# A change to a kernel

A Trainium2 kernel in raw Bass. Each change is traced through the code before it is run; then its result is given, and at the end why.

## The inputs

The reference program's inputs, by name, type and shape:

~~~text
L0_attn_a_x: float32 [4, 1024, 128]
L0_attn_a_w_wave: float32 [128, 24]
L0_attn_a_b_wave: float32 [24]
L0_attn_a_w_query: float32 [128, 128]
L0_attn_a_b_query: float32 [128]
L0_attn_a_key_weight: float32 [16]
L0_attn_a_w_se1: float32 [128, 32]
L0_attn_a_b_se1: float32 [32]
L0_attn_a_w_se2: float32 [32, 128]
L0_attn_a_b_se2: float32 [128]
L0_attn_a_w_out: float32 [128, 128]
L0_attn_b_W_in: float32 [128, 512]
L0_attn_b_W_A: float32 [256, 16]
L0_attn_b_W_B: float32 [256, 16]
L0_attn_b_W_C: float32 [256, 16]
L0_attn_b_W_out: float32 [256, 128]
L0_attn_b_norm_w: float32 [256]
L0_ffn_ln1_g: float32 [128]
L0_ffn_ln1_b: float32 [128]
L0_ffn_w_qkv: float32 [128, 384]
L0_ffn_b_qkv: float32 [384]
L0_ffn_w_o: float32 [128, 128]
L0_ffn_b_o: float32 [128]
L0_ffn_ln2_g: float32 [128]
L0_ffn_ln2_b: float32 [128]
L0_ffn_gate_w: float32 [128, 8]
L0_ffn_gate_b: float32 [8]
L0_ffn_W1: float32 [8, 128, 512]
L0_ffn_b1: float32 [8, 512]
L0_ffn_W2: float32 [8, 512, 128]
L0_ffn_b2: float32 [8, 128]
L1_attn_a_norm_w: float32 [128]
L1_attn_a_skip_w: float32 [256, 128]
L1_attn_a_in_w: float32 [256, 128]
L1_attn_a_conv_w: float32 [256, 4]
L1_attn_a_conv_b: float32 [256]
L1_attn_a_wd1: float32 [64, 256]
L1_attn_a_wd2: float32 [256, 64]
L1_attn_a_wd2_b: float32 [256]
L1_attn_a_wb: float32 [16, 256]
L1_attn_a_wc: float32 [16, 256]
L1_attn_a_A_log: float32 [256, 16]
L1_attn_a_W_D: float32 [256]
L1_attn_a_out_w: float32 [128, 256]
L1_attn_b_norm_w: float32 [128]
L1_attn_b_norm_b: float32 [128]
L1_attn_b_in_w: float32 [512, 128]
L1_attn_b_in_b: float32 [512]
L1_attn_b_conv_w: float32 [256, 1, 4]
L1_attn_b_conv_b: float32 [256]
L1_attn_b_xproj_w: float32 [33, 256]
L1_attn_b_A_log: float32 [16]
L1_attn_b_D: float32 [256]
L1_attn_b_out_w: float32 [128, 256]
L1_attn_b_out_b: float32 [128]
L1_ffn_gate_w: float32 [128, 8]
L1_ffn_gate_b: float32 [8]
L1_ffn_sw1: float32 [1, 128, 256]
L1_ffn_sb1: float32 [1, 256]
L1_ffn_sw2: float32 [1, 128, 128]
L1_ffn_sb2: float32 [1, 128]
L1_ffn_rw1: float32 [8, 128, 256]
L1_ffn_rb1: float32 [8, 256]
L1_ffn_rw2: float32 [8, 128, 128]
L1_ffn_rb2: float32 [8, 128]
L2_attn_a_attention_mask: int32 [4, 256]
L2_attn_a_ln_attn_g: float32 [128]
L2_attn_a_ln_attn_b: float32 [128]
L2_attn_a_Wq: float32 [128, 128]
L2_attn_a_bq: float32 [128]
L2_attn_a_Wk: float32 [128, 128]
L2_attn_a_bk: float32 [128]
L2_attn_a_Wv: float32 [128, 128]
L2_attn_a_bv: float32 [128]
L2_attn_a_ln_conv_g: float32 [128]
L2_attn_a_ln_conv_b: float32 [128]
L2_attn_a_conv_w: float32 [128, 32, 4]
L2_attn_a_conv_b: float32 [128]
L2_attn_a_ln_boom_g: float32 [128]
L2_attn_a_ln_boom_b: float32 [128]
L2_attn_a_Wb: float32 [512, 128]
L2_attn_a_bb: float32 [512]
L2_attn_a_Wu: float32 [128, 512]
L2_attn_a_bu: float32 [128]
L2_attn_b_W_qkv: float32 [384, 128]
L2_attn_b_b_qkv: float32 [384]
L2_attn_b_W_out: float32 [128, 128]
L2_attn_b_b_out: float32 [128]
L2_ffn_router_weight: float32 [16, 128]
L2_ffn_e_bias: float32 [16]
L2_ffn_gate_w: float32 [16, 64, 128]
L2_ffn_up_w: float32 [16, 64, 128]
L2_ffn_down_w: float32 [16, 128, 64]
L2_ffn_sh_gate_w: float32 [128, 128]
L2_ffn_sh_up_w: float32 [128, 128]
L2_ffn_sh_down_w: float32 [128, 128]
L3_attn_a_g_ln: float32 [128]
L3_attn_a_Wq: float32 [128, 128]
L3_attn_a_Wkv: float32 [128, 256]
L3_attn_a_Wo: float32 [128, 128]
L3_attn_b_Wq: float32 [128, 128]
L3_attn_b_Wk: float32 [128, 128]
L3_attn_b_Wv: float32 [128, 128]
L3_attn_b_Wo: float32 [128, 128]
L3_attn_b_Wg: float32 [16, 128]
L3_attn_b_bg: float32 [16]
L3_ffn_Wr: float32 [128, 32]
L3_ffn_br: float32 [32]
L3_ffn_Wg_s: float32 [128, 64]
L3_ffn_bg_s: float32 [64]
L3_ffn_Wu_s: float32 [128, 64]
L3_ffn_bu_s: float32 [64]
L3_ffn_Wd_s: float32 [64, 128]
L3_ffn_bd_s: float32 [128]
L3_ffn_Wg: float32 [32, 128, 64]
L3_ffn_bg: float32 [32, 64]
L3_ffn_Wu: float32 [32, 128, 64]
L3_ffn_bu: float32 [32, 64]
L3_ffn_Wd: float32 [32, 64, 128]
L3_ffn_bd: float32 [32, 128]
~~~

## The kernel

This version passes the check below. Parts that the changes do not touch are left out, as marked.

~~~python
from collections import namedtuple
from contextlib import ExitStack
import concourse.bass as bass
from concourse import mybir
F32 = mybir.dt.float32
BF16 = mybir.dt.bfloat16
I32 = mybir.dt.int32
U32 = mybir.dt.uint32
ALU = mybir.AluOpType
ACT = mybir.ActivationFunctionType
AX = mybir.AxisListType
BATCH, SEQ, C = 4, 1024, 128
TOKENS = BATCH * SEQ
TB = 512
# ... lines 15 to 22 left out
def norm(nc, name, src, dst, eps, center=True, gain=None, shift=None):
    nt = len(src)
    with ExitStack() as ctx:
# ... lines 26 to 66 left out
        def _(act):
# ... lines 68 to 71 left out
            with act.Fori(0, NTB // 2) as i:
# ... lines 73 to 80 left out
                for j in range(2):
                    act.wait_ge(s.var, i * 2 + j + 1)
                    act.wait_ge(s.rstd_ready, i * 2 + j + 1)
                    nc.scalar.activation(std[:, j, :], var_ps[:, j, :], ACT.Sqrt,
                                         bias=eps_col[:]).then_inc(s.std_ready, 1)
                if n_par:
                    for j in range(2):
# ... lines 88 to 90 left out
                        for t in range(nt):
                            nc.scalar.activation(dst[t][:, tok], dst[t][:, tok], ACT.Identity,
                                                 scale=par[:, 0, t:t + 1] if gain is not None else 1.0,
                                                 bias=par[:, 1, t:t + 1] if shift is not None else 0.0)
# ... lines 95 to 122 left out
def moe(nc, name, kind, h, x, w):
    cfg = MOE[kind]
    E, F, shared, glu = cfg["E"], cfg["F"], cfg["shared"], cfg["glu"]
    n_routed = E * F // 128
    tiles = ([-1] if shared else []) + list(range(n_routed))
    NT = len(tiles)
# ... lines 129 to 131 left out
    with ExitStack() as ctx:
# ... lines 133 to 217 left out
        def _(pe):
            pe.wait_ge(s.consts, CONSTS)
            pe.wait_ge(s.loads, 16 * len(loads))
            with pe.Fori(0, NTB) as b:
# ... lines 222 to 227 left out
                def project(n):
                    t = tiles[n]
                    rows = shared if t < 0 else 128
                    pe.wait_ge(s.gated_ready, b * NT + n + 1)
                    nc.tensor.matmul(gate_ps[0:rows, n % 2, :], sa[:] if t < 0 else wa[:, t, :], hb[:],
                                     start=True, stop=True).then_inc(s.gate, 1)
                    if glu:
                        pe.wait_ge(s.hid1_ready, b * NT + n + 1)
                        nc.tensor.matmul(up_ps[0:rows, n % 2, :], sbb[:] if t < 0 else wb[:, t, :], hb[:],
                                         start=True, stop=True).then_inc(s.up, 1)
# ... lines 238 to 243 left out
                def down(n):
# ... lines 245 to 247 left out
                    last = n == NT - 1
# ... lines 249 to 270 left out
        def _(act):
# ... lines 272 to 275 left out
            with act.Fori(0, NTB) as b:
                act.wait_ge(s.out_read, b + 1)
                nc.scalar.activation(hb[:], h[:, bass.ds(b * TB, TB)], ACT.Copy).then_inc(s.copied, 1)
                def gate(n):
# ... lines 280 to 283 left out
                    bias = 0.0
                    if t < 0 and shared_bias:
                        bias = bsa[0:rows, :]
                    elif t >= 0 and has_bias:
                        bias = ba[:, t:t + 1]
                    nc.scalar.activation(gated[0:rows, n % 2, :], gate_ps[0:rows, n % 2, :],
                                         ACT.Silu if glu else ACT.Relu, bias=bias).then_inc(s.gated_ready, 1)
                if kind in ("L0", "L1"):
                    act.wait_ge(s.route, b + 1)
                    nc.scalar.activation(rt[:], lg[:], ACT.Exp).then_inc(s.expd, 1)
# ... lines 294 to 299 left out
                nc.scalar.activation(wT[:], route_ps[0:E, :], ACT.Copy).then_inc(s.wt, 1)
# ... lines 301 to 303 left out
        def _(dve):
# ... lines 305 to 309 left out
            with dve.Fori(0, NTB) as b:
                CH = {"L0": 10, "L1": 9, "L2": 24, "L3": 7}[kind]
                links = [0]
                def link(ins):
                    links[0] += 1
                    ins.then_inc(s.chain, 1)
                    dve.wait_ge(s.chain, b * CH + links[0])
# ... lines 317 to 337 left out
                if kind in ("L0", "L1"):
                    link(add)
                    link(V.tensor_reduce(small[:, 0, :], lg[:], AX.X, ALU.max))
                    tt(lg[:], lg[:], wide(small[:, 0, :]), ALU.subtract).then_inc(s.route, 1)
# ... lines 342 to 354 left out
                elif kind == "L3":
# ... lines 356 to 358 left out
                    for q in range(SUB):
                        last = V.max(top8[:, q, :], rt[:, q, :])
                    link(last)
                    dve.nop(nofuse=True)
                    for q in range(SUB):
                        last = V.match_replace(rw[:, q, :], top8[:, q, :], rt[:, q, :], -1.0)
# ... lines 365 to 396 left out
                for n, t in enumerate(tiles):
# ... lines 398 to 401 left out
                    bias = 0.0
                    if t < 0 and shared_bias:
                        bias = bsb[0:rows, :]
                    elif t >= 0 and has_bias and glu:
                        bias = bb[:, t:t + 1]
                    if t < 0:
                        V.scalar_tensor_tensor(out=hid[0:rows, n % 2, :], in0=up_ps[0:rows, n % 2, :], scalar=bias,
# ... lines 409 to 413 left out
                    if glu:
                        V.scalar_tensor_tensor(out=hid1[:, n % 2, :], in0=up_ps[:, n % 2, :], scalar=bias,
# ... lines 416 to 418 left out
                    routed = n - (1 if shared else 0)
# ... lines 420 to 430 left out
                if shared and w.get("bias_sd") is not None:
# ... lines 432 to 436 left out
HEADS, DH = 16, 8
PARTS = 3
STACK = PARTS * PARTS * DH
MAXROW = 96
NEG = -1.0e30
def attention_inputs(nc, name, h, scratch, v_all, w):
    inter, bias = w["interleaved"], w.get("bq") is not None
    with ExitStack() as ctx:
# ... lines 445 to 447 left out
        v_ps = ctx.enter_context(nc.psum_tensor(f"{name}_v_ps", [128, TB], F32))
# ... lines 449 to 456 left out
        part = [sb(f"part{n}", [128, 2, TB], BF16) for n in range(PARTS)]
# ... lines 458 to 460 left out
        if bias:
            loads += [(bqk[:, 0:1], column(w["bq"])), (bqk[:, 1:2], column(w["bk"]))]
            if inter:
# ... lines 464 to 466 left out
        OUT = 16 * 2 * PARTS
        block = ctx.enter_context(nc.Block())
        @block.sync
        def _(sp):
            sp.sem_inc(s.written, 1)
            with nc.allow_non_contiguous_dma("biases, one value per partition"):
                for to, source in loads:
                    sp.dma_start(to, source).then_inc(s.loads, 16)
            with sp.Fori(0, BATCH) as b:
                for j in range(2):
                    for n, ready in enumerate((s.part1, s.part2, s.part3)):
                        sp.wait_ge(ready, b * 2 + j + 2)
                        for z in range(2):
                            if inter:
                                to = scratch[z, n, bass.ds(b * HEADS + j * 8, 8)].rearrange(
                                    "e d (u t) -> (d u) e t", u=16)
                                source = part[n][:, z, :].rearrange("p (e t) -> p e t", e=8)
                            else:
                                to = scratch[z, n, bass.ds(b * HEADS, HEADS)].rearrange(
                                    "e d p -> (e d) p")[:, j * TB:(j + 1) * TB]
                                source = part[n][:, z, :]
                            sp.dma_start(to, source).then_inc(s.written, 16)
            sp.wait_ge(s.written, OUT * NTB + 1)
        @block.gpsimd
        def _(pool):
# ... lines 492 to 494 left out
            with pool.Fori(0, BATCH) as b:
                for j in range(2):
# ... lines 497 to 499 left out
                    nc.gpsimd.tensor_tensor(rest[:], full[:], part[0][:], ALU.subtract).then_inc(s.rest_ready, 1)
# ... lines 501 to 503 left out
                    nc.gpsimd.tensor_tensor(rest2[:], rest[:], part[1][:], ALU.subtract).then_inc(s.rest2_ready, 1)
        @block.tensor
        def _(pe):
            pe.wait_ge(s.loads, 16 * len(loads))
            with pe.Fori(0, BATCH) as b:
                for j in range(2):
# ... lines 510 to 516 left out
                    if inter:
# ... lines 518 to 528 left out
        def _(act):
# ... lines 530 to 532 left out
            with act.Fori(0, BATCH) as b:
                for j in range(2):
                    k = b * 2 + j
                    act.wait_ge(s.v_read, k + 1)
                    nc.scalar.activation(hb[:], h[:, bass.ds(b * SEQ + j * TB, TB)], ACT.Copy).then_inc(s.copied, 1)
# ... lines 538 to 540 left out
                    for z in range(2):
                        a = nc.scalar.activation(full[:, z, :], qk_ps[:, z, :], ACT.Identity,
                                                 bias=bqk[:, z:z + 1] if bias else 0.0)
# ... lines 544 to 546 left out
                    nc.scalar.activation(part[0][:], full[:], ACT.Copy).then_inc(s.part1, 1)
        @block.vector
        def _(dve):
# ... lines 550 to 553 left out
            with dve.Fori(0, BATCH) as b:
                for j in range(2):
                    k = b * 2 + j
                    dve.wait_ge(s.v, k + 1)
                    if inter:
                        to = v_all[:, bass.ds(b * HEADS + j * 8, 8), :, 0:DH]
                        source = v_ps[:].rearrange("p (e k d) -> p e k d", e=8, k=8)
                        more = bv[:, 0:64].rearrange("p (k d) -> p k d", k=8).unsqueeze(1).to_broadcast([128, 8, 8, DH])
                        v = nc.vector.tensor_tensor(to, source, more, ALU.add)
                    else:
                        for q in range(4):
                            to = v_all[:, bass.ds(b * HEADS, HEADS), j * 4 + q, 0:DH]
                            source = v_ps[:, q * 128:(q + 1) * 128].rearrange("p (h d) -> p h d", d=DH)
                            if bias:
                                v = nc.vector.tensor_tensor(to, source, bv[:].rearrange("p (h d) -> p h d", d=DH),
                                                            ALU.add)
                            else:
                                v = nc.vector.tensor_copy(to, source)
# ... lines 572 to 578 left out
def attention(nc, name, scratch, v_all, target, w):
    causal, inter = w["causal"], w["interleaved"]
    GROUPS = BATCH * HEADS // 4
    SCALE = float(DH) ** -0.5
    with ExitStack() as ctx:
# ... lines 584 to 587 left out
        s_ps = ps("s_ps", [128, 2, 2, TB])
        max_ps = ps("max_ps", [128, 2, TB])
        o_ps = ps("o_ps", [128, TB])
        y_ps = ps("y_ps", [128, TB])
        qs = sb("qs", [128, 2, 4, SEQ], BF16)
        ks = sb("ks", [128, 2, 4, SEQ], BF16)
        vg = sb("vg", [128, 2, 4, 8, DH + 1])
        prob = sb("prob", [128, 2, 2, TB])
        halves = sb("halves", [128, 2, 16, 2])
        nmax = sb("nmax", [128, 16])
        nrest = sb("nrest", [128, 16])
        nrest2 = sb("nrest2", [128, 16])
        nparts = sb("nparts", [128, 16, PARTS], BF16)
        wo = sb("wo", [128, 4, 128])
        bo = sb("bo", [128, 1])
        total = sb("total", [128, 128])
        ident_bf = sb("ident_bf", [128, 128], BF16)
        zero_bf = sb("zero_bf", [128, TB], BF16)
        o_sb = sb("o_sb", [128, TB])
        inv = sb("inv", [128, TB])
        on = sb("on", [128, TB])
        mask_k = sb("mask_k", [128, 896], BF16) if causal else None
        mask_q = sb("mask_q", [128, 896], BF16) if causal else None
        s = semaphores(nc, name, "loads consts ones stacks0 stacks1 stack_used mx mx_read chain rows_ps rows vg_ready "
                                 "sc prob_ready pv o_copied sums inv_ready on_ready y y_read zeroed")
        stacks = (s.stacks0, s.stacks1)
        bias = w.get("bo") is not None
        LOADS = 16 * (16 + bias)
        STACKS = 16 * 4 * 6
        def units(half):
            return [(j, p) for j in range(4) for p in range(4) if not (causal and half == 0 and p >= 2)]
# ... lines 619 to 624 stand in the diff
        @block.sync
        def _(sp):
            with nc.allow_non_contiguous_dma("rows of heads of 8"):
                for g in range(4):
                    for j in range(4):
                        r = (4 * g + j) * DH
                        if g == 0 and j == 0:
                            sp.wait_ge(s.zeroed, 3)
                        sp.dma_start(wo[32 * j:32 * j + DH, g, :], w["wo"][r:r + DH, :]).then_inc(s.loads, 16)
                if bias:
                    sp.dma_start(bo[:], column(w["bo"])).then_inc(s.loads, 16)
            sp.sem_inc(s.stack_used, 2)
            with sp.Fori(0, GROUPS // 2) as i:
                for z in range(2):
                    sp.wait_ge(s.stack_used, i * 2 + z + 1)
                    for j in range(4):
                        head = bass.ds(i * 8 + z * 4 + j, 1)
                        for n in range(PARTS):
                            r = n * PARTS * DH
                            sp.dma_start(qs[r:r + 24, z, j, :],
                                         scratch[0, n:n + 1, head].rearrange("n e d p -> (n e) d p").to_broadcast(
                                             [PARTS, DH, SEQ])).then_inc(stacks[z], 16)
                            sp.dma_start(ks[r:r + 24, z, j, :],
                                         scratch[1, :, head].rearrange("n e d p -> (n e) d p")).then_inc(stacks[z], 16)
        @block.gpsimd
        def _(pool):
            pool.memset(wo[:], 0.0).then_inc(s.zeroed, 1)
            pool.memset(qs[:], 0.0).then_inc(s.zeroed, 1)
# ... lines 653 to 657 left out
            if causal:
                pool.memset(mask_k[:], 0.0).then_inc(s.consts, 1)
                pool.memset(mask_q[:], 0.0).then_inc(s.consts, 1)
                n = 5
            pool.wait_ge(s.consts, n)
            pool.affine_select(out=total[:].rearrange("p (j d) -> p j d", j=4), in_=total[:].rearrange(
                "p (j d) -> p j d", j=4), compare_op=ALU.not_equal, fill=1.0, base=-DH,
                pattern=[[-32, 4], [0, 32]], channel_multiplier=1).then_inc(s.consts, 1)
            pool.affine_select(out=ident_bf[:], in_=ident_bf[:], compare_op=ALU.not_equal, fill=1.0, base=0,
                               pattern=[[-1, 128]], channel_multiplier=1).then_inc(s.consts, 1)
            if causal:
                pool.affine_select(out=mask_k[:], in_=mask_k[:], compare_op=ALU.is_ge, fill=NEG, base=-384,
                                   pattern=[[1, 896]], channel_multiplier=-1).then_inc(s.consts, 1)
                pool.affine_select(out=mask_q[:], in_=mask_q[:], compare_op=ALU.is_ge, fill=NEG, base=384,
                                   pattern=[[-1, 896]], channel_multiplier=1).then_inc(s.consts, 1)
            pool.sem_inc(s.vg_ready, 2)
            with pool.Fori(0, GROUPS // 2) as i:
                for z in range(2):
                    pool.wait_ge(s.stack_used, i * 2 + z + 1)
                    nc.gpsimd.tensor_copy(vg[:, z], v_all[:, bass.ds(i * 8 + z * 4, 4)]).then_inc(s.vg_ready, 1)
        CONSTS = 9 if causal else 5
        @block.tensor
        def _(pe):
            pe.wait_ge(s.consts, CONSTS)
            pe.wait_ge(s.ones, 1)
# ... lines 683 to 692 stand in the diff
                    off = (q % 4) * 128
                    nc.tensor.matmul(out, ident_bf[:], mask_q[:, 384 - off:896 - off], start=True, stop=False)
# ... lines 695 to 715 stand in the diff
                    if diagonal:
                        off = (kt % 4) * 128
                        nc.tensor.matmul(s_ps[:, n % 2, e, :], ident_bf[:], mask_k[:, 384 - off:896 - off],
                                         start=True, stop=False)
                    mm = nc.tensor.matmul(s_ps[:, n % 2, e, :], ks[0:MAXROW + PARTS, z, j, kt * 128:(kt + 1) * 128],
# ... lines 721 to 843 stand in the diff
    add = outs[0].get("add", False)
    slots = 4 if n_out % 2 == 0 else 2
    with ExitStack() as ctx:
        def sb(n, shape):
            return ctx.enter_context(nc.sbuf_tensor(f"{name}_{n}", shape, F32))
        out_ps = ctx.enter_context(nc.psum_tensor(f"{name}_ps", [128, slots, TB], F32))
        weights = sb("weights", [128, n_out, nk, 128])
        bias = sb("bias", [128, n_out])
        s = semaphores(nc, name, "loads product taken")
        loads = []
        for n, o in enumerate(outs):
            o["rows"] = o["w"][0].shape[-1]
            for k in range(nk):
                kr = o["w"][k].shape[0]
                loads.append((weights[0:kr, n, k, 0:o["rows"]], o["w"][k]))
            if o.get("bias") is not None:
                loads.append((bias[0:o["rows"], n:n + 1], column(o["bias"])))
        block = ctx.enter_context(nc.Block())
        @block.sync
        def _(sp):
            with nc.allow_non_contiguous_dma("biases, one value per partition"):
                for to, source in loads:
                    sp.dma_start(to, source).then_inc(s.loads, 16)
        @block.tensor
        def _(pe):
            pe.wait_ge(s.loads, 16 * len(loads))
            with pe.Fori(0, BATCH) as b:
                for j in range(2):
                    tok = bass.ds(b * SEQ + j * TB, TB)
                    for n, o in enumerate(outs):
# ... lines 874 to 878 left out
                            mm = nc.tensor.matmul(out_ps[0:o["rows"], m % slots, :],
                                                  weights[0:kr, n, k, 0:o["rows"]], src[k][0:kr, tok],
                                                  start=(k == 0), stop=(k == nk - 1))
                        mm.then_inc(s.product, 1)
        def take(engine, compute):
            engine.sem_inc(s.taken, slots)
            engine.wait_ge(s.loads, 16 * len(loads))
            with engine.Fori(0, BATCH) as b:
                for j in range(2):
                    tok = bass.ds(b * SEQ + j * TB, TB)
                    for n, o in enumerate(outs):
# ... lines 890 to 894 left out
        if add:
            @block.vector
            def _(dve):
                def compute(n, o, dst, ps):
                    if o.get("bias") is None:
                        return nc.vector.tensor_tensor(dst, dst, ps, ALU.add)
                    return nc.vector.scalar_tensor_tensor(out=dst, in0=ps, scalar=bias[0:o["rows"], n:n + 1],
                                                          in1=dst, op0=ALU.add, op1=ALU.add)
                take(dve, compute)
        else:
            @block.scalar
            def _(act):
                def compute(n, o, dst, ps):
                    return nc.scalar.activation(
                        dst, ps, o.get("func", ACT.Identity),
                        bias=bias[0:o["rows"], n:n + 1] if o.get("bias") is not None else 0.0)
                take(act, compute)
    release(nc, s)
def causal_conv(nc, name, tiles, weight, shift):
    nt, taps = len(tiles), 4
    with ExitStack() as ctx:
# ... lines 916 to 920 left out
        s = semaphores(nc, name, "loads first chain summed done")
# ... lines 922 to 928 left out
        def _(act):
            act.wait_ge(s.loads, 32)
            with act.Fori(0, BATCH) as b:
                tok = bass.ds(b * SEQ, SEQ)
                for t in range(nt):
                    nc.scalar.activation(acc[:, t % 2], tiles[t][:, tok], ACT.Identity, bias=bt[:, t:t + 1],
                                         scale=wt[:, t, taps - 1:taps]).then_inc(s.first, 1)
                for t in range(nt):
                    act.wait_ge(s.summed, b * nt + t + 1)
                    act.nop(nofuse=True)
                    nc.scalar.activation(tiles[t][:, tok], acc[:, t % 2], ACT.Silu).then_inc(s.done, 1)
                    act.wait_ge(s.done, b * nt + t + 1)
        @block.vector
        def _(dve):
            dve.wait_ge(s.loads, 32)
            with dve.Fori(0, BATCH) as b:
                for t in range(nt):
                    dve.wait_ge(s.first, b * nt + t + 1)
                    for k in range(1, taps):
# ... lines 948 to 951 left out
                        if k < taps - 1:
                            v.then_inc(s.chain, 1)
                            dve.wait_ge(s.chain, b * (nt * 2) + t * 2 + k)
                    v.then_inc(s.summed, 1)
    release(nc, s)
def pointwise(nc, name, steps):
    s = semaphores(nc, name, "loads step")
    with ExitStack() as ctx:
        scalars, loads = {}, []
        for n, st in enumerate(steps):
# ... lines 962 to 966 left out
        def _(sp):
            with nc.allow_non_contiguous_dma("one value per partition"):
                for to, source in loads:
                    sp.dma_start(to, source).then_inc(s.loads, 16)
        @block.vector
        def _(dve):
            if loads:
                dve.wait_ge(s.loads, 16 * len(loads))
            with dve.Fori(0, BATCH) as b:
                tok = bass.ds(b * SEQ, SEQ)
                for n, st in enumerate(steps):
# ... lines 978 to 986 left out
def grouped_conv(nc, name, h, target, weight, shift):
    with ExitStack() as ctx:
        def sb(n, shape):
            return ctx.enter_context(nc.sbuf_tensor(f"{name}_{n}", shape, F32))
        ps = ctx.enter_context(nc.psum_tensor(f"{name}_ps", [128, 2, TB], F32))
# ... lines 992 to 1007 left out
        def _(pe):
            pe.wait_ge(s.loads, 80)
            with pe.Fori(0, BATCH) as b:
# ... lines 1011 to 1019 left out
        def _(dve):
            dve.sem_inc(s.taken, 2)
            dve.wait_ge(s.loads, 80)
            with dve.Fori(0, BATCH) as b:
                for j in range(2):
                    tok = bass.ds(b * SEQ + j * TB, TB)
                    dve.wait_ge(s.product, b * 2 + j + 1)
                    nc.vector.scalar_tensor_tensor(out=target[:, tok], in0=ps[:, j, :], scalar=bt[:],
                                                   in1=target[:, tok], op0=ALU.add, op1=ALU.add).then_inc(s.taken, 1)
    release(nc, s)
def pooled_mix(nc, name, q, k, v, target):
    with ExitStack() as ctx:
# ... lines 1032 to 1034 left out
        inv = sb("inv", [128, SEQ])
# ... lines 1036 to 1040 left out
        def _(pool):
            pool.iota(count[:], pattern=[[1, SEQ]], base=1, channel_multiplier=0).then_inc(s.consts, 1)
            pool.memset(one[:], 1.0).then_inc(s.consts, 1)
        @block.vector
        def _(dve):
# ... lines 1046 to 1049 left out
            V.reciprocal(inv[:], t1[:]).then_inc(s.setup, 1)
            dve.wait_ge(s.setup, 2)
            with dve.Fori(0, BATCH) as b:
                tok = bass.ds(b * SEQ, SEQ)
                steps = (
                    lambda: V.tensor_tensor_scan(t1[:], one[:], q[:, tok], 0.0, ALU.mult, ALU.add),
                    lambda: V.tensor_tensor(t1[:], t1[:], inv[:], ALU.mult),
                    lambda: V.tensor_tensor(t1[:], t1[:], k[:, tok], ALU.mult),
                    lambda: V.tensor_tensor_scan(t2[:], one[:], t1[:], 0.0, ALU.mult, ALU.add),
                    lambda: V.tensor_tensor(t2[:], t2[:], inv[:], ALU.mult),
                    lambda: V.tensor_tensor(t2[:], t2[:], v[:, tok], ALU.mult),
                    lambda: V.tensor_tensor(target[:, tok], target[:, tok], t2[:], ALU.add),
                )
                for n, step in enumerate(steps):
# ... lines 1064 to 1066 left out
def mean_gate(nc, name, xc, gate, w_c):
    with ExitStack() as ctx:
# ... lines 1069 to 1099 left out
        def _(act):
            act.sem_inc(s.c_ready, 2)
            act.sem_inc(s.g_ready, 2)
            with act.Fori(0, BATCH) as b:
                for j in range(2):
                    act.wait_ge(s.c_product, b * 2 + j + 1)
                    nc.scalar.activation(c[:, j, :], c_ps[:, j, :], ACT.Copy).then_inc(s.c_ready, 1)
# ... lines 1107 to 1111 left out
def selective_scan(nc, name, u, b_rows, c_rows, y, delta=None, a_log=None, decay_rows=None):
    N, NT = 16, 2
    shared_decay = decay_rows is not None
    with ExitStack() as ctx:
# ... lines 1116 to 1118 left out
        y_ps = ctx.enter_context(nc.psum_tensor(f"{name}_y_ps", [128, NT, 2, TB], F32))
# ... lines 1120 to 1125 left out
        hs = sb("hs", [128, SEQ])
        hc = sb("hc", [128, 2, SEQ])
        s = semaphores(nc, name, "loads consts a_step rows rows_read decay_ready bu_ready state hc_ready summed y_read")
# ... lines 1129 to 1152 left out
        def _(pe):
# ... lines 1154 to 1165 left out
            with pe.Fori(0, BATCH) as b:
                repeat(b, 0)
                for n in range(N):
                    if n + 1 < N:
                        repeat(b, n + 1)
                    for t in range(NT):
                        k = n * NT + t
                        pe.wait_ge(s.hc_ready, b * K + k + 3)
                        if n == 0:
                            pe.wait_ge(s.y_read, b * NT + t + 1)
# ... lines 1176 to 1180 left out
        def _(act):
# ... lines 1182 to 1189 left out
            with act.Fori(0, BATCH) as b:
                for n in range(N):
# ... lines 1192 to 1199 left out
                    if not shared_decay:
                        for t in range(NT):
# ... lines 1202 to 1204 left out
                            nc.scalar.activation(decay[:, k % 2], delta[t][:, bass.ds(b * SEQ, SEQ)], ACT.Exp,
                                                 scale=a_col[:, t, n:n + 1]).then_inc(s.decay_ready, 1)
# ... lines 1207 to 1309 left out
def gated_linear_attention(nc, name, q, k, v, gate, y):
    NT = 8
    with ExitStack() as ctx:
# ... lines 1313 to 1315 left out
        y_ps = ctx.enter_context(nc.psum_tensor(f"{name}_y_ps", [128, 2, TB], F32))
# ... lines 1317 to 1435 left out
SUBS = TB // 128
def wave_attention_weights(nc, name, h, rows, attn, index, p):
    WH, H, S = 3 * WAVE_HEADS, WAVE_HEADS, SAMPLES
    with ExitStack() as ctx:
# ... lines 1440 to 1458 left out
        sc = sb("sc", [128, SUBS * H, S])
        first = sb("first", [128, 1])
# ... lines 1461 to 1522 left out
        def _(dve):
# ... lines 1524 to 1536 left out
            with dve.Fori(0, BATCH) as b:
                for j in range(2):
# ... lines 1539 to 1557 left out
                    for f, (scale, shift) in enumerate(((15.0, 1.0), (16.0, 0.0), (9.5, 0.5))):
                        last = V.tensor_scalar(wave_f[:, f], wave_f[:, f], scale, shift, ALU.mult, ALU.add)
# ... lines 1560 to 1583 left out
                    for q in range(SUBS):
                        last = tt(sc[:, q * H:(q + 1) * H, :], rel[:, q].unsqueeze(1).to_broadcast([128, H, S]),
# ... lines 1586 to 1614 left out
def wave_gather(nc, name, rows, attn, index, out):
    NT, H, S = TOKENS // 128, WAVE_HEADS, SAMPLES
# ... lines 1617 to 1685 left out
    s = semaphores(nc, name, "done")
# ... lines 1687 to 1722 left out
def program(nc, a, x_dram, out_dram, stages):
    with ExitStack() as ctx:
# ... lines 1725 to 1732 left out
        scratch = nc.dram_tensor("heads", (2, PARTS, BATCH * HEADS, DH, SEQ), BF16, kind="Internal").ap()
        for n in stages:
            if n in (1, 3):
                p = sub_params(a, "L0_ffn_")
                norm(nc, f"n{n}", [x], [xn], 1e-5)
                with ExitStack() as inner:
                    h = inner.enter_context(nc.sbuf_tensor(f"h{n}", [128, TOKENS], F32))
                    v_all = inner.enter_context(nc.sbuf_tensor(f"v{n}", [128, BATCH * HEADS, 8, DH + 1], F32))
# ... lines 1741 to 1751 left out
            if n == 0:
                p = sub_params(a, "L0_attn_a_")
                norm(nc, f"n{n}", [x], [xn], 1e-5)
                with ExitStack() as inner:
                    tile = lambda m, r=128: inner.enter_context(nc.sbuf_tensor(f"{m}{n}", [r, TOKENS], F32))
                    o = tile("o")
                    rows = nc.dram_tensor("rows", (TOKENS, C), F32, kind="Internal").ap()
# ... lines 1759 to 1789 left out
            if n == 4:
                p = sub_params(a, "L1_attn_a_")
                norm(nc, f"n{n}", [x], [xn], 1e-5)
                with ExitStack() as inner:
# ... lines 1794 to 1804 left out
                    with ExitStack() as rows_ctx:
                        rows = {c: rows_ctx.enter_context(nc.sbuf_tensor(f"rows_{c}{n}", [16, TOKENS], F32))
# ... lines 1807 to 1864 left out
            if n == 10:
                p = sub_params(a, "L2_attn_b_")
                norm(nc, f"n{n}", [x], [xn], 1e-5)
                with ExitStack() as inner:
                    v_all = inner.enter_context(nc.sbuf_tensor(f"v{n}", [128, BATCH * HEADS, 8, DH + 1], F32))
# ... lines 1870 to 1874 left out
            if n == 12:
# ... lines 1876 to 1878 left out
                with ExitStack() as inner:
                    v_all = inner.enter_context(nc.sbuf_tensor(f"v{n}", [128, BATCH * HEADS, 8, DH + 1], F32))
# ... lines 1881 to 1943 left out
~~~

## The check

Each version is built for the chip and then run in the instruction-level simulator with its race detector on. The run must end, and the outputs must be finite and agree with the reference within bounds. A version can fail by a data race, a semaphore race, a deadlock, NaN or inf, wrong values, a read of memory that it has not written, or a refusal by the build. The simulator fills memory that was never written with NaN and refuses most reads of bytes that still belong to an earlier tile.

## Change 1, to the kernel above

~~~diff
--- before.py
+++ after.py
@@ -619,6 +619,10 @@
         def maxima(half):
             return [(j, half * 4 + q, kh) for j in range(4) for q in range(4) for kh in range(2)
                     if not (causal and kh == 1 and half == 0)]
+        def shared(half, n):
+            nm = len(maxima(1 - half))
+            return min(nm, -(-nm * (n + 1) // (len(units(half)) - 4)))
+        SUMS_AT, PROJECT_AT = (1, 4)
         NU = len(units(0)) + len(units(1))
         NM = len(maxima(0)) + len(maxima(1))
         block = ctx.enter_context(nc.Block())
@@ -683,10 +687,10 @@
             pe.wait_ge(s.loads, LOADS)
             nc.tensor.matmul(o_ps[:], zero_bf[:, 0:128], zero_bf[:], start=True, stop=True).then_inc(
                 s.pv, 1)
-            def maximum(i, z, half, n):
+            def maximum(G, z, half, n):
                 j, q, kh = maxima(half)[n]
                 k = n + (len(maxima(0)) if half else 0)
-                pe.wait_ge(s.mx_read, (i * 2 + z) * NM + k + 1)
+                pe.wait_ge(s.mx_read, G * NM + k + 1)
                 out = max_ps[:, n % 2, :]
                 diagonal = causal and kh == q // 4
                 if diagonal:
@@ -695,21 +699,20 @@
                 nc.tensor.matmul(out, qs[0:STACK, z, j, q * 128:(q + 1) * 128],
                                  ks[0:STACK, z, j, kh * TB:(kh + 1) * TB],
                                  start=not diagonal, stop=True).then_inc(s.mx, 1)
-            def turn(i, z, half, j2):
-                k = (i * 2 + z) * 4 + half * 2 + j2
+            def turn(G, half, j2):
                 if j2 == 0:
-                    pe.wait_ge(s.chain, ((i * 2 + z) * 2 + half) * 5 + 5)
-                pe.wait_ge(s.rows, k + 1)
+                    pe.wait_ge(s.chain, (G * 2 + half) * 5 + 5)
+                pe.wait_ge(s.rows, (G * 2 + half) * 2 + j2 + 1)
                 for jj in range(2):
                     for q in range(4):
                         mm = nc.tensor.matmul(max_ps[MAXROW:MAXROW + PARTS, jj, q * 128:(q + 1) * 128],
                                               nparts[:, (j2 * 2 + jj) * 4 + q, :], ident_bf[:],
                                               start=True, stop=True)
                 mm.then_inc(s.rows_ps, 1)
-            def scores(i, z, half, n):
+            def scores(G, z, half, n):
                 j, p = units(half)[n]
                 k = n + (len(units(0)) if half else 0)
-                pe.wait_ge(s.prob_ready, (i * 2 + z) * NU + k + 1)
+                pe.wait_ge(s.prob_ready, G * NU + k + 1)
                 for e in range(2):
                     kt = 2 * p + e
                     diagonal = causal and kt // 4 == half
@@ -721,123 +724,186 @@
                                           qs[0:MAXROW + PARTS, z, j, half * TB:(half + 1) * TB],
                                           start=not diagonal, stop=True)
                 mm.then_inc(s.sc, 1)
-            def values(i, z, half, n):
+            def values(G, z, half, n):
                 j, p = units(half)[n]
                 k = n + (len(units(0)) if half else 0)
-                pe.wait_ge(s.prob_ready, (i * 2 + z) * NU + k + 3)
+                pe.wait_ge(s.prob_ready, G * NU + k + 3)
                 if n == 0:
-                    pe.wait_ge(s.o_copied, (i * 2 + z) * 2 + half + 1)
+                    pe.wait_ge(s.o_copied, G * 2 + half + 1)
                 last_pair = max(pp for jj, pp in units(half) if jj == j)
                 for e in range(2):
                     mm = nc.tensor.matmul(o_ps[32 * j:32 * j + DH + 1, :], vg[:, z, j, 2 * p + e, :],
                                           prob[:, n % 2, e, :], start=(p == 0 and e == 0),
                                           stop=(p == last_pair and e == 1), skip_group_check=True)
                 mm.then_inc(s.pv, 1)
-            def project(i, z, half):
-                k = (i * 2 + z) * 2 + half
-                pe.wait_ge(s.o_copied, k + 2)
-                pe.wait_ge(s.y_read, k + 1)
+            def sums(it):
+                pe.wait_ge(s.o_copied, it + 2)
+                pe.wait_ge(s.y_read, it + 1)
                 nc.tensor.matmul(y_ps[:], total[:], o_sb[:], start=True, stop=True).then_inc(s.sums, 1)
-                pe.wait_ge(s.on_ready, k + 2)
-            def project2(i, z, half, g):
+            def project(it, g):
+                pe.wait_ge(s.on_ready, it + 2)
                 nc.tensor.matmul(y_ps[:], wo[:, g, :], on[:], start=True, stop=True).then_inc(s.y, 1)
-            def maximum_pass(i, z, half):
-                for n in range(len(maxima(half))):
-                    maximum(i, z, half, n)
-                for j2 in range(2):
-                    turn(i, z, half, j2)
-            with pe.Fori(0, GROUPS // 4) as b:
+            def operands(b, g):
+                pe.wait_ge(stacks[g % 2], (b * 2 + g // 2 + 1) * STACKS)
+                pe.wait_ge(s.vg_ready, b * 4 + g + 3)
+            def half_step(b, g, half, first, last):
+                G, z = b * 4 + g, g % 2
+                it = G * 2 + half
+                nu = len(units(half))
+                next_half, next_z, next_G = 1 - half, (z + half) % 2, G + half
+                done = 0
+                pe.wait_ge(s.rows, it * 2 + 2)
+                for n in range(nu):
+                    if n == min(1, nu // 2):
+                        pe.wait_ge(s.rows, it * 2 + 3)
+                    scores(G, z, half, n)
+                    if n >= 1:
+                        values(G, z, half, n - 1)
+                    if n == 1 and not last and half == 1:
+                        operands(b, g + 1)
+                    while not last and done < shared(half, n):
+                        maximum(next_G, next_z, next_half, done)
+                        done += 1
+                    if n == SUMS_AT and not first:
+                        sums(it - 1)
+                    if n == PROJECT_AT and not first:
+                        project(it - 1, g if half else (g + 3) % 4)
+                    if n >= nu - 2 and not last:
+                        turn(next_G, next_half, n - (nu - 2))
+                values(G, z, half, nu - 1)
+                if half == 1:
+                    pe.sem_inc(s.stack_used, 1)
+            operands(0, 0)
+            for n in range(len(maxima(0))):
+                maximum(0, 0, 0, n)
+            for j2 in range(2):
+                turn(0, 0, j2)
+            for g in range(4):
+                for half in range(2):
+                    half_step(0, g, half, first=g + half == 0, last=False)
+            with pe.Fori(1, BATCH - 1) as b:
                 for g in range(4):
-                    i, z = b * 2 + g // 2, g % 2
-                    pe.wait_ge(stacks[z], (i + 1) * STACKS)
-                    pe.wait_ge(s.vg_ready, i * 2 + z + 3)
                     for half in range(2):
-                        maximum_pass(i, z, half)
-                        pe.wait_ge(s.rows, (i * 2 + z) * 4 + half * 2 + 3)
-                        n_units = len(units(half))
-                        for n in range(n_units + 1):
-                            if n < n_units:
-                                scores(i, z, half, n)
-                            if n >= 1:
-                                values(i, z, half, n - 1)
-                        project(i, z, half)
-                        project2(i, z, half, g)
-                    pe.sem_inc(s.stack_used, 1)
+                        half_step(b, g, half, first=False, last=False)
+            for g in range(4):
+                for half in range(2):
+                    half_step(BATCH - 1, g, half, first=False, last=g == 3 and half == 1)
+            sums(GROUPS * 2 - 1)
+            project(GROUPS * 2 - 1, 3)
         @block.scalar
         def _(act):
             act.sem_inc(s.rows, 1)
             act.sem_inc(s.prob_ready, 2)
             act.sem_inc(s.o_copied, 1)
             act.wait_ge(s.consts, CONSTS)
-            with act.Fori(0, GROUPS // 2) as i:
+            def rows(G, z, half, j2):
+                act.wait_ge(s.rows_ps, (G * 2 + half) * 2 + j2 + 1)
+                nc.scalar.activation(qs[MAXROW:MAXROW + PARTS, z, 2 * j2:2 * j2 + 2, half * TB:(half + 1) * TB],
+                                     max_ps[MAXROW:MAXROW + PARTS, :, :], ACT.Copy).then_inc(s.rows, 1)
+            def half_step(G, z, half, last):
+                nu = len(units(half))
+                base = G * NU + (len(units(0)) if half else 0)
+                for n in range(nu):
+                    act.wait_ge(s.sc, base + n + 1)
+                    act.wait_ge(s.pv, base + n)
+                    nc.scalar.activation(prob[:, n % 2], s_ps[:, n % 2], ACT.Exp,
+                                         scale=SCALE).then_inc(s.prob_ready, 1)
+                    if n >= nu - 2 and not last:
+                        rows(G + half, (z + half) % 2, 1 - half, n - (nu - 2))
+                act.wait_ge(s.pv, base + nu + 1)
+                act.wait_ge(s.on_ready, G * 2 + half + 1)
+                nc.scalar.activation(o_sb[:], o_ps[:], ACT.Copy).then_inc(s.o_copied, 1)
+            for j2 in range(2):
+                rows(0, 0, 0, j2)
+            with act.Fori(0, GROUPS // 2 - 1) as i:
                 for z in range(2):
                     for half in range(2):
-                        for j2 in range(2):
-                            act.wait_ge(s.rows_ps, (i * 2 + z) * 4 + half * 2 + j2 + 1)
-                            nc.scalar.activation(
-                                qs[MAXROW:MAXROW + PARTS, z, 2 * j2:2 * j2 + 2, half * TB:(half + 1) * TB],
-                                max_ps[MAXROW:MAXROW + PARTS, :, :], ACT.Copy).then_inc(s.rows, 1)
-                        n_units = len(units(half))
-                        for n in range(n_units):
-                            k = (i * 2 + z) * NU + n + (len(units(0)) if half else 0)
-                            act.wait_ge(s.sc, k + 1)
-                            act.wait_ge(s.pv, k)
-                            nc.scalar.activation(prob[:, n % 2], s_ps[:, n % 2], ACT.Exp,
-                                                 scale=SCALE).then_inc(s.prob_ready, 1)
-                        k = (i * 2 + z) * NU + n_units + (len(units(0)) if half else 0)
-                        act.wait_ge(s.pv, k + 1)
-                        act.wait_ge(s.inv_ready, (i * 2 + z) * 2 + half + 1)
-                        nc.scalar.activation(o_sb[:], o_ps[:], ACT.Copy).then_inc(s.o_copied, 1)
+                        half_step(i * 2 + z, z, half, last=False)
+            for z in range(2):
+                for half in range(2):
+                    half_step(GROUPS - 2 + z, z, half, last=z == 1 and half == 1)
         @block.vector
         def _(dve):
             dve.sem_inc(s.mx_read, 2)
-            dve.sem_inc(s.inv_ready, 1)
             dve.sem_inc(s.on_ready, 1)
             dve.sem_inc(s.y_read, 1)
             dve.wait_ge(s.loads, LOADS)
             V = nc.vector
             dve.wait_ge(s.zeroed, 3)
             V.memset(ks[MAXROW:MAXROW + PARTS], 1.0).then_inc(s.ones, 1)
-            with dve.Fori(0, BATCH) as b:
+            def maximum(G, half, n):
+                j, q, kh = maxima(half)[n]
+                k = G * NM + n + (len(maxima(0)) if half else 0)
+                dve.wait_ge(s.mx, k + 1)
+                V.reduce_max(halves[:, 0, j * 4 + q % 4, kh:kh + 1], max_ps[:, n % 2, :],
+                             AX.X).then_inc(s.mx_read, 1)
+            def split_maxima(G, half):
+                it = G * 2 + half
+                dve.wait_ge(s.mx_read, (G + half) * NM + (0 if half else len(maxima(0))) + 2)
+                hs = halves[:, 0, :, 0:1 if causal and half == 0 else 2]
+                V.tensor_reduce(nmax[:], hs, AX.X, ALU.max, negate=True).then_inc(s.chain, 1)
+                dve.wait_ge(s.chain, it * 5 + 1)
+                V.tensor_copy(nparts[:, :, 0], nmax[:]).then_inc(s.chain, 1)
+                dve.wait_ge(s.chain, it * 5 + 2)
+                V.tensor_tensor(nrest[:], nmax[:], nparts[:, :, 0], ALU.subtract).then_inc(s.chain, 1)
+                dve.wait_ge(s.chain, it * 5 + 3)
+                V.tensor_copy(nparts[:, :, 1], nrest[:]).then_inc(s.chain, 1)
+                dve.wait_ge(s.chain, it * 5 + 4)
+                V.tensor_tensor(nparts[:, :, 2], nrest[:], nparts[:, :, 1], ALU.subtract).then_inc(s.chain, 1)
+            def normalise(it):
+                dve.wait_ge(s.sums, it + 1)
+                V.reciprocal(inv[:], y_ps[:]).then_inc(s.inv_ready, 1)
+                dve.wait_ge(s.inv_ready, it + 1)
+                V.tensor_tensor(on[:], o_sb[:], inv[:], ALU.mult).then_inc(s.on_ready, 1)
+            def add_output(b, g, half):
+                it = (b * 4 + g) * 2 + half
+                dve.wait_ge(s.y, it + 1)
+                if inter:
+                    to = target[:, bass.ds(b * SEQ, SEQ)].rearrange("p (t u) -> p u t", u=16)[
+                        :, 8 * half:8 * half + 8, :]
+                    source = y_ps[:].rearrange("p (u t) -> p u t", u=8)
+                else:
+                    to = target[:, bass.ds(b * SEQ + half * TB, TB)]
+                    source = y_ps[:]
+                if bias and g == 0:
+                    V.scalar_tensor_tensor(out=to, in0=source, scalar=bo[:], in1=to, op0=ALU.add,
+                                           op1=ALU.add).then_inc(s.y_read, 1)
+                else:
+                    V.tensor_tensor(to, to, source, ALU.add).then_inc(s.y_read, 1)
+            def half_step(b, g, half, first, last):
+                G = b * 4 + g
+                it = G * 2 + half
+                done = 0
+                for n in range(len(units(half))):
+                    while not last and done < shared(half, n):
+                        maximum(G + half, 1 - half, done)
+                        done += 1
+                    if n == SUMS_AT and not first:
+                        normalise(it - 1)
+                    if n == PROJECT_AT and not first:
+                        if half:
+                            add_output(b, g, 0)
+                        elif g:
+                            add_output(b, g - 1, 1)
+                        else:
+                            add_output(b - 1, 3, 1)
+                if not last:
+                    split_maxima(G + half, 1 - half)
+            for n in range(len(maxima(0))):
+                maximum(0, 0, n)
+            split_maxima(0, 0)
+            for g in range(4):
+                for half in range(2):
+                    half_step(0, g, half, first=g + half == 0, last=False)
+            with dve.Fori(1, BATCH - 1) as b:
                 for g in range(4):
-                    i, z = b * 2 + g // 2, g % 2
                     for half in range(2):
-                        it = (i * 2 + z) * 2 + half
-                        nm = len(maxima(half))
-                        for n, (j, q, kh) in enumerate(maxima(half)):
-                            k = (i * 2 + z) * NM + n + (len(maxima(0)) if half else 0)
-                            dve.wait_ge(s.mx, k + 1)
-                            V.reduce_max(halves[:, 0, j * 4 + q % 4, kh:kh + 1], max_ps[:, n % 2, :],
-                                         AX.X).then_inc(s.mx_read, 1)
-                        k = (i * 2 + z) * NM + nm + (len(maxima(0)) if half else 0)
-                        dve.wait_ge(s.mx_read, k + 2)
-                        hs = halves[:, 0, :, 0:1 if causal and half == 0 else 2]
-                        V.tensor_reduce(nmax[:], hs, AX.X, ALU.max, negate=True).then_inc(s.chain, 1)
-                        dve.wait_ge(s.chain, it * 5 + 1)
-                        V.tensor_copy(nparts[:, :, 0], nmax[:]).then_inc(s.chain, 1)
-                        dve.wait_ge(s.chain, it * 5 + 2)
-                        V.tensor_tensor(nrest[:], nmax[:], nparts[:, :, 0], ALU.subtract).then_inc(s.chain, 1)
-                        dve.wait_ge(s.chain, it * 5 + 3)
-                        V.tensor_copy(nparts[:, :, 1], nrest[:]).then_inc(s.chain, 1)
-                        dve.wait_ge(s.chain, it * 5 + 4)
-                        V.tensor_tensor(nparts[:, :, 2], nrest[:], nparts[:, :, 1], ALU.subtract).then_inc(s.chain, 1)
-                        dve.wait_ge(s.sums, it + 1)
-                        V.reciprocal(inv[:], y_ps[:]).then_inc(s.inv_ready, 1)
-                        dve.wait_ge(s.inv_ready, it + 2)
-                        V.tensor_tensor(on[:], o_sb[:], inv[:], ALU.mult).then_inc(s.on_ready, 1)
-                        dve.wait_ge(s.y, it + 1)
-                        if inter:
-                            to = target[:, bass.ds(b * SEQ, SEQ)].rearrange("p (t u) -> p u t", u=16)[
-                                :, 8 * half:8 * half + 8, :]
-                            source = y_ps[:].rearrange("p (u t) -> p u t", u=8)
-                        else:
-                            to = target[:, bass.ds(b * SEQ + half * TB, TB)]
-                            source = y_ps[:]
-                        if bias and g == 0:
-                            V.scalar_tensor_tensor(out=to, in0=source, scalar=bo[:], in1=to, op0=ALU.add,
-                                                   op1=ALU.add).then_inc(s.y_read, 1)
-                        else:
-                            V.tensor_tensor(to, to, source, ALU.add).then_inc(s.y_read, 1)
+                        half_step(b, g, half, first=False, last=False)
+            for g in range(4):
+                for half in range(2):
+                    half_step(BATCH - 1, g, half, first=False, last=g == 3 and half == 1)
+            normalise(GROUPS * 2 - 1)
+            add_output(BATCH - 1, 3, 1)
     release(nc, s)
 def project(nc, name, src, outs):
     n_out, nk = len(outs), len(src)
~~~

### Trace

1. The diff in order.
 - Helpers: `shared(half, n)` paces the next half's maxima, and `SUMS_AT, PROJECT_AT = (1, 4)`.
 - PE: `maximum`, `turn`, `scores` and `values` take G. They touch `max_ps`, `s_ps`, `o_ps`, and `mx_read`, `chain`, `rows`, `prob_ready`, `o_copied`.
 - PE: `sums` and `project` work one half late on `y_ps`. `operands` waits for `stacks` and `vg_ready`. `half_step` interleaves everything, and `stack_used` rises right after the last `values`.
 - ACT: `rows` of the next half follow the last two exps. The `o_sb` copy now waits on `on_ready`.
 - DVE: the maxima are interleaved, `split_maxima` ends a half, and `normalise` and `add_output` are delayed. The initial `inv_ready` increment is gone.

2. Pacing. Non-causal: `units` has 16 entries and `maxima` 32, so `shared(half, 0)` is ceil(32/12) = 3, n=1 gives 6, and n=11 gives 32. Causal half 0: 8 units, `maxima(1)` has 32, so n=0 gives 8 and n=3 gives 32. Causal half 1: 16 units, `maxima(0)` has 16, so n=0 gives 2 and n=7 gives 16. The maxima end before the turns at nu-2 in each form, and `PROJECT_AT` 4 lies below 8. PE and DVE share the counts and their order.

3. Turn counts. For half 0, `turn(next_G, 1)` waits for `chain` at (2G+1)*5+5, and `split_maxima(G, 1)` gives that total. For half 1, next_G = G+1 and the iteration is 2G+2 on both engines. The numbers agree.

4. Can the `y_ps` chain block or overwrite? For it=1, `sums(0)` waits for `o_copied` 2 (initial 1 plus one copy) and `y_read` 1. `normalise(0)` waits for `sums` 1 and makes `inv_ready` 1, which it waits for without the old seed. `on_ready` then becomes 2, and `project(0)` waits for 2, so the reciprocal has read `y_ps`. `add_output` waits for `y` 1 and makes `y_read` 2, which `sums(1)` wants. The epilogue covers it=63. The `inv_ready` change of base is consistent.

5. Can `o_sb` be overwritten early? The copy for `it` waits for `on_ready` at it+1, given by `normalise(it-1)`. That multiply followed the `sums` wait, so both readers of the earlier `o_sb` are done. Closed.

6. Deadlock at a boundary? PE at n=nu-2 issues `scores`, then `turn` 0, which needs DVE's chain. DVE needs only maxima and a projection PE has already issued. ACT performs exp nu-2 and then `rows` 0. PE at nu-1 issues `scores`, which needs exp nu-3, `values(nu-2)`, and `turn` 1, which needs `rows` 0. ACT's exp nu-1 needs a `pv` of base+nu-1, which includes the seed. All move forward.

7. `max_ps` has three users: maxima written by PE, `reduce_max` by DVE, and the turned rows in partitions 96 to 98 of both banks, read by ACT in `rows`. Which wait keeps the first maxima of a step behind ACT's second `rows` read?
 Prologue by hand: `rows` starts at 1. `turn(0, 0, 0)` waits for 1, and ACT's read makes it 2. `turn(0, 0, 1)` waits for 2, writes both banks again, and raises `rows_ps` to 2. ACT then reads `max_ps[MAXROW:MAXROW + PARTS, :, :]` and makes `rows` 3.
 In `half_step(0, 0, 0)`, `pe.wait_ge(s.rows, it * 2 + 2)` asks for 2, already met by the first read. `scores` 0 asks for `prob_ready` 1 against a seed of 2. At n=0 the `while` issues `maximum(0, 0, 1, 0)`, and the wait for 3 comes only under `n == min(1, nu // 2)`, at n=1.

8. Does something else order that maximum? Its wait is `mx_read` at NM*0 + 32 + 1 = 33 in the non-causal form. The seed 2 plus 32 reductions is 34, all before `split_maxima`. DVE never waits for ACT's rows. The causal form asks for 16+1 = 17 against 18. So PE may write all 128 partitions of bank 0, and the next maximum bank 1, while ACT reads partitions 96 to 98. The Trainium skill's PSUM page calls a TensorE write beside a ScalarE read in one bank and quadrant a collision. These are also the same bytes, so the row values could be replaced.

9. Is it the same in a middle step? For it=9, `rows` 20 is the first read and 21 the second. The first wait is for 20, already passed in `turn` 1. The previous `values(nu - 1)` waits only for the last exp, and ACT issues `rows` j2=1 after that exp. `scores` 0 asks for the exp before the last. Nothing covers the second read, so the question in step 7 stands in every step that issues maxima at n=0.

10. Is the delayed rows wait sound for `scores` itself? Unit 0 uses j=0, which `rows` j2=0 writes, and j=2 starts at n=8 or n=4, after the wait for it*2+3. That side holds; only the maxima are exposed.

11. `pe.sem_inc(s.stack_used, 1)` now stands right behind `values(G, z, 1, nu - 1)`. Formerly `project` waited for `o_copied` of that half, hence for the last `pv`, before it. `stack_used` lets Pool rewrite `vg[:, z]`. If the increment runs as a sequencer instruction, the skill's PSUM page says it can fire while the matmul is in flight, so the last read of `vg` may be unprotected. How `sem_inc` is emitted is not printed, so this is a second, weaker suspicion of the same kind.

12. `nparts` reuse: the next `split_maxima` follows `mx` waits on matmuls issued after `turn` 1, and matmuls complete in program order, so the transposes have read it. New activations use legal PSUM reads and SBUF writes, and no buffer grows.

13. Weighing: the counts, the projection chain and the deadlock question close. The unordered pair of step 7 appears in the first half step for every form, before any output, and no semaphore path joins ACT's second rows read to PE's first maxima. A detector that follows semaphores should report it on any schedule. The forecast is a data race on `max_ps`.

Verdict before the run: it fails with a data race (chance of passing: 5 in 100).

### Result

The version failed with a data race.

~~~text
PsumBankConflict: PSUM bank conflict (core 0): Activation READ(a1_max_ps) and the earlier PE WRITE(a1_max_ps) both use PSUM bank 4, partitions 96-127, and nothing orders them: the earlier instruction is PE instruction #300 and engine Activation is only synchronized with PE instructions through #297.
Prior Instruction I-2661 :  PE Matmult wait:S[a1_mx_read]>=33 out=[dt.float32@a1_max_ps_set:[[1024, 128], [1, 512]]] in=[dt.bfloat16@a1_ks_set:[[8192, 72], [1, 512]], dt.bfloat16@a1_qs_set+512:[[8192, 72], [1, 128]]] start_tensor_calc=True stop_tensor_calc=True tile_size=(128, 128) tile_position=(0, 0)  update:S[a1_mx]++1
Current Instruction I-8069 : ACT Activation wait:S[a1_rows_ps]>=2 out=[dt.bfloat16@a1_qs_set+788480:[[8192, 3], [1024, 2], [1, 512]]] in=[dt.float32@a1_max_ps_set+98304:[[1024, 3], [1, 1024]], 0, 1, 0] func=ActivationFunctionType.Copy  update:S[a1_rows]++1
~~~

## Trying a fix

Step 7 found it: PE #300, `mx_read` >= 33, is that first maximum, against ACT's read at `rows_ps` >= 2. Starting maxima at n=1 puts them behind the `rows` wait and, for half 1, `operands`. Step 11's increment gains a `pv` wait.

~~~diff
--- before.py
+++ after.py
@@ -622,5 +622,5 @@
         def shared(half, n):
             nm = len(maxima(1 - half))
-            return min(nm, -(-nm * (n + 1) // (len(units(half)) - 4)))
+            return min(nm, -(-nm * (n + 1) // (len(units(half)) - 4))) if n else 0
         SUMS_AT, PROJECT_AT = (1, 4)
         NU = len(units(0)) + len(units(1))
@@ -773,4 +773,5 @@
                 values(G, z, half, nu - 1)
                 if half == 1:
+                    pe.wait_ge(s.pv, (G + 1) * NU + 1)
                     pe.sem_inc(s.stack_used, 1)
             operands(0, 0)
~~~

Every first maximum now follows the wait for `it * 2 + 3` and, in half 1, the operand waits that the old n=0 maxima preceded. PE and DVE share the new counts, still complete by n=11, 3 or 7. The `pv` total is one initial increment plus NU per group, all issued before its wait, so it cannot block. A second hidden race in the delayed projection is the remaining risk. Chance of passing: 88 in 100.

The patched version passed the check.

The run confirms that the reported conflict is gone; the version was not run on a chip. The patch cures it, giving up maxima beside unit 0. The `pv` wait was not tested alone, so whether it was needed stays open. "Still complete by n=11, 3 or 7" repeats a slip: causal half 1 reaches 16 at n=11. "Every first maximum" excludes the prologue's, which have no earlier rows read.

## Why change 1 failed

The rule comes from the message and the Trainium skill's PSUM page: a TensorE write and a ScalarE read in one bank and quadrant at the same time raise `PSUM_COLLISION`, and colliding reads mostly return wrong data. Before the change, PE waited for a half's second rows read before its `scores`, hence before the next `maximum_pass`. The maximum also overwrites the very rows ACT reads (harm on a chip: not run).

The trace in hindsight. The trace's forecast was right, and steps 7 and 8 decided it.

Step 2 is false in "n=7 gives 16": ceil(16*8/12) is 11, and 16 comes at n=11, still before nu-2. Step 4 is false in "covers it=63": GROUPS is 16, so the epilogue handles 31.

The trace missed a likely further fault: in half 1, maxima of the next group at n=0 read its `qs` and `ks` before `operands(b, g + 1)` at n=1. The patched version starts these maxima at n=1, behind that call. The first run stopped at the `max_ps` conflict, so no run shows this fault by itself.

Step 11 rested on how `sem_inc` is emitted, which is not printed. The patched version keeps the increment on PE and puts a wait for the group's full `pv` total ahead of it. That orders the last `vg` read in either case, but the result does not settle whether the doubt was real.

To carry over. When work of the next iteration is interleaved into the current one, check for each early access to a PSUM bank and quadrant that another engine also uses that some wait, direct or through a chain of waits, orders it after that engine's last earlier access there, and for each early read that its operands' writes are ordered before it in the same way.
